# Reordering of the vector and scalar engine steps in the first gather stage, so that edge norms and attention dots interleave differently with the node pipeline

A Trainium2 kernel in raw Bass, reviewed for correctness before it was run.

## The reference

~~~python
import numpy as np
import jax
import jax.numpy as jnp
def _softmax(x, axis=-1):
    return jax.nn.softmax(x, axis=axis)
def _gelu(x):
    return jax.nn.gelu(x, approximate=True)
def _silu(x):
    return jax.nn.silu(x)
def _sigmoid(x):
    return jax.nn.sigmoid(x)
def _layernorm(x, axis=-1, eps=1e-05):
    m = jnp.mean(x, axis=axis, keepdims=True)
    v = jnp.var(x, axis=axis, keepdims=True)
    return (x - m) / jnp.sqrt(v + eps)
def _scatter_add(tgt, idx, src, axis=0):
    return tgt.at[idx].add(src)
def _segment_sum(src, seg, n):
    return jax.ops.segment_sum(src, seg, n)
kernel_name = 'mk_gnn_preln_d4_gnn_r64_074131'
def setup_inputs(seed: int=0):
    np.random.seed(seed)
    _w = jnp.asarray
    def _rec_inputs():
        import jax
        import jax.numpy as jnp
        _gk = jax.random.key(seed)
        x = -0.0005121 + 1.001 * jax.random.normal(jax.random.fold_in(_gk, 1), (100000, 32), jnp.float32)
        src = jax.random.randint(jax.random.fold_in(_gk, 2), (50000,), 0, 100000, jnp.int32)
        dst = jax.random.randint(jax.random.fold_in(_gk, 3), (50000,), 0, 100000, jnp.int32)
        _o = jnp.argsort(dst, stable=True)
        src = src[_o]
        dst = dst[_o]
        edge_type_86 = jax.random.randint(jax.random.fold_in(_gk, 13), (50000,), 0, 86, jnp.int32)
        return (x, src, dst, edge_type_86)
    x, src, dst, edge_type_86 = _rec_inputs()
    def _L0_gnn_setup():
        import jax, jax.numpy as jnp
        import numpy as np
        N = 100000
        F = 32
        E = 25000
        NEG_SLOPE = 0.2
        key = jax.random.key(seed)
        ks = jax.random.split(key, 6)
        x = jax.random.normal(ks[0], (N, F), dtype=jnp.float32)
        edge_index = jax.random.randint(ks[1], (2, E), 0, N, dtype=jnp.int32)
        scale = 1.0 / np.sqrt(F)
        W = jax.random.normal(ks[2], (F, F), dtype=jnp.float32) * scale
        att_src = jax.random.normal(ks[3], (F,), dtype=jnp.float32) * scale
        att_dst = jax.random.normal(ks[4], (F,), dtype=jnp.float32) * scale
        bias = jax.random.normal(ks[5], (F,), dtype=jnp.float32) * 0.01
        return {'x': x, 'edge_index': edge_index, 'W': W, 'att_src': att_src, 'att_dst': att_dst, 'bias': bias}
    _L0_gnn_all = _L0_gnn_setup()
    _L0_gnn_in = {k: v for k, v in _L0_gnn_all.items() if k in ('W', 'att_src', 'att_dst', 'bias')}
    del _L0_gnn_all
    def _L1_gnn_setup():
        import jax, jax.numpy as jnp
        import numpy as np
        N_NODES = 100000
        N_EDGES = 25000
        IN_C, HID_C, OUT_C = (32, 64, 32)
        def _sage_conv(x, src, dst, W_l, W_r, b, num_nodes):
            msg = x[src]
            agg = jax.ops.segment_sum(msg, dst, num_segments=num_nodes)
            deg = jax.ops.segment_sum(jnp.ones((src.shape[0],), dtype=x.dtype), dst, num_segments=num_nodes)
            mean = agg / jnp.maximum(deg, 1.0)[:, None]
            return mean @ W_l.T + x @ W_r.T + b
        key = jax.random.key(seed)
        ks = jax.random.split(key, 9)
        x = jax.random.normal(ks[0], (N_NODES, IN_C), dtype=jnp.float32)
        edge_index = jax.random.randint(ks[1], (2, N_EDGES), 0, N_NODES, dtype=jnp.int64)
        s1 = 1.0 / np.sqrt(IN_C)
        s2 = 1.0 / np.sqrt(HID_C)
        W1_l = jax.random.uniform(ks[2], (HID_C, IN_C), minval=-s1, maxval=s1, dtype=jnp.float32)
        W1_r = jax.random.uniform(ks[3], (HID_C, IN_C), minval=-s1, maxval=s1, dtype=jnp.float32)
        b1 = jax.random.uniform(ks[4], (HID_C,), minval=-s1, maxval=s1, dtype=jnp.float32)
        W2_l = jax.random.uniform(ks[5], (OUT_C, HID_C), minval=-s2, maxval=s2, dtype=jnp.float32)
        W2_r = jax.random.uniform(ks[6], (OUT_C, HID_C), minval=-s2, maxval=s2, dtype=jnp.float32)
        b2 = jax.random.uniform(ks[7], (OUT_C,), minval=-s2, maxval=s2, dtype=jnp.float32)
        return {'x': x, 'W1_l': W1_l, 'W1_r': W1_r, 'b1': b1, 'W2_l': W2_l, 'W2_r': W2_r, 'b2': b2, 'edge_index': edge_index}
    _L1_gnn_all = _L1_gnn_setup()
    _L1_gnn_in = {k: v for k, v in _L1_gnn_all.items() if k in ('W1_l', 'W1_r', 'b1', 'W2_l', 'W2_r', 'b2')}
    del _L1_gnn_all
    def _L2_gnn_setup():
        import jax, jax.numpy as jnp
        import numpy as np
        N_NODES = 100000
        N_RADIAL = 16
        N_CONICAL = 16
        key = jax.random.key(seed)
        k1, k2, k3, k4 = jax.random.split(key, 4)
        x = jax.random.normal(k1, (N_NODES, 32), dtype=jnp.float32)
        edge_index = jax.random.randint(k2, (2, 25000), 0, N_NODES, dtype=jnp.int32)
        W1 = jax.random.normal(k3, (32, 128), dtype=jnp.float32) * 0.1
        b1 = jnp.zeros((128,), dtype=jnp.float32)
        W2 = jax.random.normal(k4, (128, 32), dtype=jnp.float32) * 0.1
        b2 = jnp.zeros((32,), dtype=jnp.float32)
        return {'x': x, 'edge_index': edge_index, 'W1': W1, 'b1': b1, 'W2': W2, 'b2': b2}
    _L2_gnn_all = _L2_gnn_setup()
    _L2_gnn_in = {k: v for k, v in _L2_gnn_all.items() if k in ('W1', 'b1', 'W2', 'b2')}
    del _L2_gnn_all
    def _L3_gnn_setup():
        import jax, jax.numpy as jnp
        import numpy as np
        N_NODES = 50000
        N_EDGES = 12500
        INP_DIM = 32
        OUT_DIM = 32
        ATTN_DIM = 32
        NUM_RELS = 86
        NUM_BASES = 16
        GAMMA = 0.0
        key = jax.random.key(seed)
        ks = jax.random.split(key, 12)
        return {'h': jax.random.normal(ks[0], (N_NODES, INP_DIM), jnp.float32), 'weight': jax.random.normal(ks[1], (NUM_BASES, INP_DIM, OUT_DIM), jnp.float32), 'w_comp': jax.random.normal(ks[2], (NUM_RELS, NUM_BASES), jnp.float32), 'self_loop_weight': jax.random.normal(ks[3], (INP_DIM, OUT_DIM), jnp.float32), 'A1_w': jax.random.normal(ks[4], (ATTN_DIM, INP_DIM), jnp.float32), 'A1_b': jax.random.normal(ks[5], (ATTN_DIM,), jnp.float32), 'A2_w': jax.random.normal(ks[6], (ATTN_DIM, INP_DIM), jnp.float32), 'A2_b': jax.random.normal(ks[7], (ATTN_DIM,), jnp.float32), 'rel_emb': jax.random.normal(ks[8], (NUM_RELS, ATTN_DIM), jnp.float32), 'src': jax.random.randint(ks[9], (N_EDGES,), 0, N_NODES, jnp.int32), 'dst': jax.random.randint(ks[10], (N_EDGES,), 0, N_NODES, jnp.int32), 'etype': jax.random.randint(ks[11], (N_EDGES,), 0, NUM_RELS, jnp.int32)}
    _L3_gnn_all = _L3_gnn_setup()
    _L3_gnn_in = {k: v for k, v in _L3_gnn_all.items() if k in ('weight', 'w_comp', 'self_loop_weight', 'A1_w', 'A1_b', 'A2_w', 'A2_b', 'rel_emb')}
    del _L3_gnn_all
    return {'x': x, 'src': src, 'dst': dst, 'edge_type_86': edge_type_86, 'L0_gnn_W': _L0_gnn_in['W'], 'L0_gnn_att_src': _L0_gnn_in['att_src'], 'L0_gnn_att_dst': _L0_gnn_in['att_dst'], 'L0_gnn_bias': _L0_gnn_in['bias'], 'L1_gnn_W1_l': _L1_gnn_in['W1_l'], 'L1_gnn_W1_r': _L1_gnn_in['W1_r'], 'L1_gnn_b1': _L1_gnn_in['b1'], 'L1_gnn_W2_l': _L1_gnn_in['W2_l'], 'L1_gnn_W2_r': _L1_gnn_in['W2_r'], 'L1_gnn_b2': _L1_gnn_in['b2'], 'L2_gnn_W1': _L2_gnn_in['W1'], 'L2_gnn_b1': _L2_gnn_in['b1'], 'L2_gnn_W2': _L2_gnn_in['W2'], 'L2_gnn_b2': _L2_gnn_in['b2'], 'L3_gnn_weight': _L3_gnn_in['weight'], 'L3_gnn_w_comp': _L3_gnn_in['w_comp'], 'L3_gnn_self_loop_weight': _L3_gnn_in['self_loop_weight'], 'L3_gnn_A1_w': _L3_gnn_in['A1_w'], 'L3_gnn_A1_b': _L3_gnn_in['A1_b'], 'L3_gnn_A2_w': _L3_gnn_in['A2_w'], 'L3_gnn_A2_b': _L3_gnn_in['A2_b'], 'L3_gnn_rel_emb': _L3_gnn_in['rel_emb']}
def reference(x, src, dst, edge_type_86, L0_gnn_W, L0_gnn_att_src, L0_gnn_att_dst, L0_gnn_bias, L1_gnn_W1_l, L1_gnn_W1_r, L1_gnn_b1, L1_gnn_W2_l, L1_gnn_W2_r, L1_gnn_b2, L2_gnn_W1, L2_gnn_b1, L2_gnn_W2, L2_gnn_b2, L3_gnn_weight, L3_gnn_w_comp, L3_gnn_self_loop_weight, L3_gnn_A1_w, L3_gnn_A1_b, L3_gnn_A2_w, L3_gnn_A2_b, L3_gnn_rel_emb):
    import jax
    import jax.numpy as jnp
    def _L0_gnn_ref(x, edge_index, W, att_src, att_dst, bias):
        import jax, jax.numpy as jnp
        import numpy as np
        N = 100000
        F = 32
        E = 25000
        NEG_SLOPE = 0.2
        h = x @ W
        loops = jnp.arange(N, dtype=edge_index.dtype)
        src = jnp.concatenate([edge_index[0], loops])
        dst = jnp.concatenate([edge_index[1], loops])
        a_src = h @ att_src
        a_dst = h @ att_dst
        e = jax.nn.leaky_relu(a_src[src] + a_dst[dst], NEG_SLOPE)
        m = jax.ops.segment_max(e, dst, num_segments=N)
        ex = jnp.exp(e - m[dst])
        denom = jax.ops.segment_sum(ex, dst, num_segments=N)
        alpha = ex / denom[dst]
        out = jax.ops.segment_sum(alpha[:, None] * h[src], dst, num_segments=N)
        return out + bias
    def _L1_gnn_ref(x, W1_l, W1_r, b1, W2_l, W2_r, b2, edge_index):
        import jax, jax.numpy as jnp
        import numpy as np
        N_NODES = 100000
        N_EDGES = 25000
        IN_C, HID_C, OUT_C = (32, 64, 32)
        def _sage_conv(x, src, dst, W_l, W_r, b, num_nodes):
            msg = x[src]
            agg = jax.ops.segment_sum(msg, dst, num_segments=num_nodes)
            deg = jax.ops.segment_sum(jnp.ones((src.shape[0],), dtype=x.dtype), dst, num_segments=num_nodes)
            mean = agg / jnp.maximum(deg, 1.0)[:, None]
            return mean @ W_l.T + x @ W_r.T + b
        src, dst = (edge_index[0], edge_index[1])
        h = _sage_conv(x, src, dst, W1_l, W1_r, b1, N_NODES)
        h = jax.nn.relu(h)
        out = _sage_conv(h, src, dst, W2_l, W2_r, b2, N_NODES)
        return out
    def _L2_gnn_ref(x, edge_index, W1, b1, W2, b2):
        import jax, jax.numpy as jnp
        import numpy as np
        N_NODES = 100000
        N_RADIAL = 16
        N_CONICAL = 16
        radial = x[:, :N_RADIAL]
        conical = x[:, N_RADIAL:N_RADIAL + N_CONICAL]
        i, j = (edge_index[0], edge_index[1])
        rows = jnp.concatenate([i, j])
        cols = jnp.concatenate([j, i])
        neighbor_sum = jax.ops.segment_sum(conical[cols], rows, num_segments=N_NODES)
        deg = jax.ops.segment_sum(jnp.ones_like(rows, dtype=x.dtype), rows, num_segments=N_NODES)
        deg = jnp.clip(deg, 1.0)[:, None]
        agg = neighbor_sum / deg
        combined = jnp.concatenate([radial, agg], axis=1)
        h = jax.nn.relu(combined @ W1 + b1)
        out = h @ W2 + b2
        return out
    def _L3_gnn_ref(h, weight, w_comp, self_loop_weight, A1_w, A1_b, A2_w, A2_b, rel_emb, src, dst, etype):
        import jax, jax.numpy as jnp
        import numpy as np
        N_NODES = 50000
        N_EDGES = 12500
        INP_DIM = 32
        OUT_DIM = 32
        ATTN_DIM = 32
        NUM_RELS = 86
        NUM_BASES = 16
        GAMMA = 0.0
        E = src.shape[0]
        N = h.shape[0]
        x = h[src]
        y = h[dst]
        c = w_comp[etype]
        xb = jnp.einsum('ei,bio->ebo', x, weight)
        msg = jnp.einsum('eb,ebo->eo', c, xb)
        x_hat = x @ A1_w.T + A1_b
        y_hat = y @ A2_w.T + A2_b + rel_emb[etype]
        scale = jnp.sqrt(jnp.asarray(INP_DIM, h.dtype))
        a = jnp.tanh(jax.nn.relu(jnp.sum(x_hat * y_hat, axis=-1) / scale))
        a = jnp.where(a > GAMMA, a, jnp.zeros_like(a))
        nei = jax.ops.segment_sum(a[:, None] * msg, dst, num_segments=N)
        last_e = jax.ops.segment_max(jnp.arange(E, dtype=jnp.int32), dst, num_segments=N)
        last_e = jnp.clip(last_e, 0, E - 1)
        curr = h[src[last_e]] @ self_loop_weight
        in_deg = jax.ops.segment_sum(jnp.ones((E,), h.dtype), dst, num_segments=N)
        h_new = jnp.where((in_deg > 0)[:, None], nei + curr, jnp.zeros_like(nei))
        return jax.nn.relu(h_new)
    edge_index = jnp.stack([src, dst])
    h = jnp.maximum(_layernorm(x, axis=-1), 0.0)
    x = x + _L0_gnn_ref(h, edge_index, L0_gnn_W, L0_gnn_att_src, L0_gnn_att_dst, L0_gnn_bias)
    h = jnp.maximum(_layernorm(x, axis=-1), 0.0)
    x = x + _L1_gnn_ref(h, L1_gnn_W1_l, L1_gnn_W1_r, L1_gnn_b1, L1_gnn_W2_l, L1_gnn_W2_r, L1_gnn_b2, edge_index)
    h = jnp.maximum(_layernorm(x, axis=-1), 0.0)
    x = x + _L2_gnn_ref(h, edge_index, L2_gnn_W1, L2_gnn_b1, L2_gnn_W2, L2_gnn_b2)
    h = jnp.maximum(_layernorm(x, axis=-1), 0.0)
    x = x + _L3_gnn_ref(h, L3_gnn_weight, L3_gnn_w_comp, L3_gnn_self_loop_weight, L3_gnn_A1_w, L3_gnn_A1_b, L3_gnn_A2_w, L3_gnn_A2_b, L3_gnn_rel_emb, src, dst, edge_type_86)
    return x
_drawn_inputs = setup_inputs
def setup_inputs(seed=0):
    import zlib
    import numpy as np
    out = dict(_drawn_inputs(seed))
    spreads = {'L2_gnn_b1': (0.0, 0.1), 'L2_gnn_b2': (0.0, 0.1)}
    factors = {}
    for name, (base, spread) in spreads.items():
        noise = np.random.default_rng([zlib.crc32(name.encode()), seed]).standard_normal(out[name].shape)
        drawn = base * np.exp(spread * noise) if base else spread * noise
        out[name] = jnp.asarray(drawn.astype(out[name].dtype))
    for name, factor in factors.items():
        out[name] = (out[name] * factor).astype(out[name].dtype)
    return out
~~~

## The kernel before

This version passed the check below.

Parts that the change does not touch are left out, as marked.

~~~python
import concourse.bass as bass
from concourse import mybir
from contextlib import ExitStack
f32 = mybir.dt.float32
i32 = mybir.dt.int32
ALU = mybir.AluOpType
ACT = mybir.ActivationFunctionType
AX = mybir.AxisListType
P = 128
F = 32
N, E = 100000, 50000
C = 28
Q = C // 4
EC = 14
ET = EC * C
EPAD = P * ET
NC = 28
NT = NC * C
NPAD = P * NT
NTRASH = NPAD + P
PAIRS = EC // 2
CARRY = F + 1
OUTSIDE = 1 << 20
HID1, HID2 = 64, 128
CON = 16
CW = CON + 1
NREL, NB = 86, 16
RT = 3 * F + NB
EPS = 1e-5
NEG = -1.0e38
# ... lines 31 to 34 left out
def dve_norm(nc, dve, w, x, out, T, n, done=None, lo=0, hi=F, meanwhile=(None, None)):
# ... lines 36 to 50 left out
    if done is not None:
        last.then_inc(done, 1)
    else:
        dve.drain()
def act_norm(nc, act, w, T, n):
    act_square(nc, act, w, T, n)
    act_root(nc, act, w, T, n)
# ... lines 58 to 68 left out
class Norm:
    def __init__(self, nc, ctx, g, stage, T, norms):
        self.xc = ctx.enter_context(nc.sbuf_tensor(f"{stage}_xc", [P, T, F], f32))
        self.sq = ctx.enter_context(nc.sbuf_tensor(f"{stage}_sq", [P, T, F], f32))
        self.stat = ctx.enter_context(nc.sbuf_tensor(f"{stage}_stat", [P, 4, T], f32))
# ... lines 74 to 84 left out
class Ends:
    EARLY = 7
    def __init__(self, nc, ctx, g):
        self.g = g
        self.ring = ctx.enter_context(nc.sbuf_tensor("ends_ring", [P, 2, 2, C, F], f32))
        self.idx = ctx.enter_context(nc.sbuf_tensor("ends_idx", [P, 2, 2, C], i32))
# ... lines 91 to 102 left out
def stage_setup(nc, g, ends):
    with ExitStack() as ctx:
        sb = lambda name, shape, dt=f32: ctx.enter_context(nc.sbuf_tensor(name, shape, dt))
# ... lines 106 to 111 left out
        pw = ctx.enter_context(nc.psum_tensor("p_watt", [P, 512], f32))
        pa = ctx.enter_context(nc.psum_tensor("p_all", [P, 512], f32))
# ... lines 114 to 163 left out
        def _(dve):
# ... lines 165 to 174 left out
            nc.vector.tensor_tensor(g.same[:], dwf[:, 1, :], dwf[:, 0, :], ALU.is_equal)
            nc.vector.tensor_tensor(g.more[:], dwf[:, 1, :], dwf[:, 2, :], ALU.is_equal)
            dve.drain()
            nc.vector.tensor_scalar(g.end[:], g.more[:], -1.0, 1.0, ALU.mult, ALU.add)
            nc.vector.tensor_tensor_scan(g.pre[:], g.same[:], g.same[:], 1.0, ALU.mult, ALU.mult)
            nc.vector.tensor_tensor_scan(g.suf[:, ::-1], g.more[:, ::-1], g.more[:, ::-1], 1.0, ALU.mult, ALU.mult)
            nc.vector.tensor_scalar(endf[:], g.more[:], float(OUTSIDE), None, ALU.mult)
            dve.drain()
            nc.vector.tensor_tensor(endf[:], endf[:], dwf[:, 1, :], ALU.add)
# ... lines 184 to 214 left out
def stage_carry(nc, g, stage, parts, reverse=False, greatest=False):
    n = sum(p.shape[1] for p in parts)
    with ExitStack() as ctx:
        own = ctx.enter_context(nc.sbuf_tensor(f"{stage}_own", [P, n], f32))
        row = ctx.enter_context(nc.sbuf_tensor(f"{stage}_row", [n, P + 1], f32))
        cut = ctx.enter_context(nc.sbuf_tensor(f"{stage}_cut", [n, P], f32))
        pr = ctx.enter_context(nc.psum_tensor(f"{stage}_prow", [n, P], f32))
        pc = ctx.enter_context(nc.psum_tensor(f"{stage}_pcol", [P, n], f32))
        copied, turned, scanned, back = g.carry_sems
        g.carries += 1
        now = g.carries
        block = ctx.enter_context(nc.Block())
        @block.vector
        def _(dve):
            k = 0
            for part in parts:
                nc.vector.tensor_copy(own[:, k:k + part.shape[1]], part)
                k += part.shape[1]
            nc.vector.memset(row[:, P:P + 1] if reverse else row[:, 0:1], NEG if greatest else 0.0)
            if greatest:
                nc.vector.tensor_scalar(cut[:], g.preall[0:n, :], -NEG, NEG, ALU.mult, ALU.add)
            dve.drain().then_inc(copied, 1)
            dve.wait_ge(turned, now)
            if reverse:
                nc.vector.tensor_tensor_scan(row[:, 0:P][:, ::-1], g.sufall[0:n, ::-1], pr[:, ::-1], 0.0, ALU.mult, ALU.add)
            elif greatest:
                nc.vector.tensor_tensor_scan(row[:, 1:P + 1], cut[:], pr[:], NEG, ALU.add, ALU.max)
            else:
                nc.vector.tensor_tensor_scan(row[:, 1:P + 1], g.preall[0:n, :], pr[:], 0.0, ALU.mult, ALU.add)
            dve.drain().then_inc(scanned, 1)
            dve.wait_ge(back, now)
            nc.vector.tensor_copy((g.carry_back if reverse else g.carry)[:, 0:n], pc[:])
        @block.tensor
        def _(pe):
            pe.wait_ge(copied, now)
            nc.tensor.transpose(pr[:], own[:], g.ident[:]).then_inc(turned, 1)
            pe.wait_ge(scanned, now)
            nc.tensor.transpose(pc[:], row[:, 1:P + 1] if reverse else row[:, 0:P], g.ident[0:n, 0:n]).then_inc(back, 1)
def stage_first_gather(nc, g, ends):
    st = "s1"
    with ExitStack() as ctx:
        sb = lambda name, shape, dt=f32: ctx.enter_context(nc.sbuf_tensor(f"{st}_{name}", shape, dt))
        pb = lambda name: ctx.enter_context(nc.psum_tensor(f"{st}_{name}", [P, 1024], f32))
        S = lambda name: g.sem(f"{st}_{name}")
        w = Norm(nc, ctx, g, st, C, 12 * PAIRS)
        ring = ends.ring
        hedge = sb("h_edge", [P, 2 * C, F])
        dots = sb("dots", [P, 5, C])
        x0 = sb("x0", [P, 2, C, F])
        x1 = sb("x1", [P, 2, C, F])
        x2 = sb("x2", [P, 2, C, F])
        gt = sb("g", [P, 2, C, F])
        hd = sb("h_node", [P, 2, C, F])
        tsb = sb("h_T", [P, Q * P])
        hid = sb("hid_T", [P, 2, Q * P])
        pT, pW, pH, pG = pb("pT"), pb("pW"), pb("pH"), pb("pG")
        rows = ends.rows
        x0_here = [S("x0_here0"), S("x0_here1")]
        ring_free, h_edge_ready = S("ring_free"), S("h_edge_ready")
        h0_ready, h1_ready, turned, turned_sb = S("h0_ready"), S("h1_ready"), S("turned"), S("turned_sb")
        w_done, hid_done, hid_sb, gr_done = S("w_done"), S("hid_done"), S("hid_sb"), S("gr_done")
        x1_ready, x2_ready, stored, dense_free = S("x1_ready"), S("x2_ready"), S("stored"), S("dense_free")
        block = ctx.enter_context(nc.Block())
        GAT = 16 * 2 * C
        def norms_before(i, a):
            return i * 12 + (6 * a + 5)
        def cols(t, k, n=C * F):
            return t.rearrange("(p t) f -> p (t f)", p=P)[:, bass.ds(k * (C * F), n)]
        @block.sync
        def _(sp):
            def load_x(k, b):
                sp.dma_start(x0[:, b].rearrange("p t f -> p (t f)"), cols(g.x, k)).then_inc(x0_here[b], 16)
            sp.sem_inc(dense_free, 2)
            ends.load_idx(sp, 1, 1)
            for a in range(2):
                load_x(a, a)
            def turn(i, more):
                for a in range(2):
                    for m in range(2):
                        k, b = i * 4 + (2 * a + m), m
                        sp.wait_ge(x1_ready, k + 1)
                        sp.dma_start(cols(g.X1, k), x1[:, b].rearrange("p t f -> p (t f)")).then_inc(stored, 16)
                        if more or a == 0:
                            load_x(k + 2, b)
                        sp.wait_ge(x2_ready, k + 1)
                        sp.dma_start(cols(g.X2, k), x2[:, b].rearrange("p t f -> p (t f)")).then_inc(stored, 16)
                        sp.dma_start(cols(g.G, k), gt[:, b].rearrange("p t f -> p (t f)")).then_inc(stored, 16)
                        sp.wait_ge(stored, (k + 1) * 48)
                        sp.sem_inc(dense_free, 1)
                    if more:
                        sp.wait_ge(rows[a], i * GAT + GAT)
                        ends.load_idx(sp, i * 2 + (a + 2), a)
            with sp.Fori(0, PAIRS - 1) as i:
                turn(i, True)
            turn(PAIRS - 1, False)
        @block.gpsimd
        def _(pool):
            pool_wait(g, pool)
            ends.gather(pool, 0, range(Ends.EARLY, C))
            pool_wait(g, pool, (ends.idx_here[1], 32))
            ends.gather(pool, 1, range(C))
            with pool.Fori(1, PAIRS) as i:
                for a in range(2):
                    pool_wait(g, pool, (ends.idx_here[a], i * 32 + 32), (ring_free, i * 2 + (a + 1)))
                    ends.gather(pool, a, range(C))
        @block.vector
        def _(dve):
            def node_a(b, turn, n):
                dve.wait_ge(x0_here[b], turn * 16 + 16)
                dve_norm(nc, dve, w, x0[:, b], hd[:, 0], C, n, h0_ready)
                nc.vector.tensor_tensor(x0[:, b], x0[:, b], bc_tile(g.bias0[:], C), ALU.add)
                dve.drain()
            def node_b(k, b, n):
                dve.wait_ge(dense_free, k + 1)
                dve.wait_ge(w_done, k + 1)
                nc.vector.tensor_tensor(x1[:, b], x0[:, b], pW[:, 0:C * F].rearrange("p (t f) -> p t f", f=F), ALU.add)
                dve.drain().then_inc(x1_ready, 1)
                dve_norm(nc, dve, w, x1[:, b], hd[:, 1], C, n, h1_ready)
                nc.vector.tensor_tensor(x2[:, b], x1[:, b], bc_tile(g.b1out[:], C), ALU.add)
            def node_c(k, b):
                for half in range(2):
                    dve.wait_ge(gr_done, k * 2 + (half + 1))
                    pv = (pG, pH)[half][:, 0:C // 2 * 2 * F].rearrange("p (t c) -> p t c", c=2 * F)
                    ts = slice(half * (C // 2), (half + 1) * (C // 2))
                    nc.vector.tensor_tensor(x2[:, b, ts, :], x2[:, b, ts, :], pv[:, :, F:2 * F], ALU.add)
                    nc.vector.tensor_copy(gt[:, b, ts, :], pv[:, :, 0:F])
                dve.drain().then_inc(x2_ready, 1)
            def edge_norm(i, a, half, n):
                if half == 0:
                    dve.wait_ge(rows[a], i * GAT + GAT)
                    dve.wait_ge(ring_free, i * 2 + (a + 2))
                dve_norm(nc, dve, w, ring[:, a, half], hedge[:, half * C:(half + 1) * C, :], C, n)
            def edge_dots(c):
                for k, (half, v) in enumerate(((0, 0), (1, 1), (1, 2))):
                    nc.vector.tensor_tensor(w.xc[:], hedge[:, half * C:(half + 1) * C, :],
                                            bc_tile(g.watt[:, v, :], C), ALU.mult)
                    dve.drain()
                    nc.vector.tensor_reduce(dots[:, k, :], w.xc[:], AX.X, ALU.add)
                    dve.drain()
                nc.vector.tensor_tensor(dots[:, 3, :], dots[:, 0, :], dots[:, 1, :], ALU.add)
                dve.drain()
                nc.vector.scalar_tensor_tensor(out=g.e_edge[:, bass.ds(c * C, C)], in0=dots[:, 3, :], scalar=0.2,
                                               in1=dots[:, 3, :], op0=ALU.mult, op1=ALU.max)
                nc.vector.scalar_tensor_tensor(out=g.e_self[:, bass.ds(c * C, C)], in0=dots[:, 2, :], scalar=0.2,
                                               in1=dots[:, 2, :], op0=ALU.mult, op1=ALU.max)
                dve.drain().then_inc(h_edge_ready, 1)
            node_a(0, 0, 0)
            node_b(0, 0, 1)
            node_a(1, 0, 2)
            node_c(0, 0)
            node_b(1, 1, 3)
            node_a(0, 1, 4)
            node_c(1, 1)
            def step(i, a, more):
                c, k, n0 = i * 2 + a, i * 4 + (2 * a + 2), norms_before(i, a)
                node_b(k, 0, n0)
                node_a(1, c + 1, n0 + 1)
                edge_norm(i, a, 0, n0 + 2)
                node_c(k, 0)
                node_b(k + 1, 1, n0 + 3)
                if more:
                    node_a(0, c + 2, n0 + 4)
                edge_norm(i, a, 1, n0 + (5 if more else 4))
                edge_dots(c)
                node_c(k + 1, 1)
            with dve.Fori(0, PAIRS - 1) as i:
                for a in range(2):
                    step(i, a, True)
            step(PAIRS - 1, 0, False)
            edge_norm(PAIRS - 1, 1, 0, w.norms - 2)
            edge_norm(PAIRS - 1, 1, 1, w.norms - 1)
            edge_dots(EC - 1)
        @block.scalar
        def _(act):
            act.sem_inc(ring_free, 2)
            def bring(n):
                act.wait_ge(turned, n + 1)
                nc.scalar.copy(tsb[:], pT[:, 0:Q * P]).then_inc(turned_sb, 1)
            def hidden(k):
                for half in range(2):
                    act.wait_ge(hid_done, k * 2 + (half + 1))
                    nc.scalar.activation(hid[:, half, :], pH[:, 0:Q * P], ACT.Relu, bias=g.b1col[:, 0:1]).then_inc(hid_sb, 1)
            def keep_edges(c, a):
                act.wait_ge(h_edge_ready, c + 1)
                nc.scalar.copy(g.agg[:, bass.ds(c * C, C), :], hedge[:, 0:C, :])
                nc.scalar.copy(g.xd[:, bass.ds(c * C, C), :], ring[:, a, 1])
                act.drain().then_inc(ring_free, 1)
            act_norm(nc, act, w, C, 0)
            bring(0)
            act_norm(nc, act, w, C, 1)
            bring(1)
            act_norm(nc, act, w, C, 2)
            hidden(0)
            bring(2)
            act_norm(nc, act, w, C, 3)
            bring(3)
            act_norm(nc, act, w, C, 4)
            hidden(1)
            bring(4)
            def step(i, a, more):
                c, k, n0 = i * 2 + a, i * 4 + (2 * a + 2), norms_before(i, a)
                act_norm(nc, act, w, C, n0)
                bring(k * 2 + 1)
                act_norm(nc, act, w, C, n0 + 1)
                hidden(k)
                act_norm(nc, act, w, C, n0 + 2)
                bring(k * 2 + 2)
                act_norm(nc, act, w, C, n0 + 3)
                bring(k * 2 + 3)
                if more:
                    act_norm(nc, act, w, C, n0 + 4)
                hidden(k + 1)
                act_norm(nc, act, w, C, n0 + (5 if more else 4))
                if more:
                    bring(k * 2 + 4)
                keep_edges(c, a)
            with act.Fori(0, PAIRS - 1) as i:
                for a in range(2):
                    step(i, a, True)
            step(PAIRS - 1, 0, False)
            act_norm(nc, act, w, C, w.norms - 2)
            act_norm(nc, act, w, C, w.norms - 1)
            keep_edges(EC - 1, 1)
        @block.tensor
        def _(pe):
            def project(k):
                pe.wait_ge(h0_ready, k + 1)
                pe_quads(nc, pT, hd[:, 0], g.ident[:], Q, turned)
                pe.wait_ge(turned_sb, k * 2 + 1)
                for q in range(Q):
                    last = nc.tensor.matmul(pW[:, q * P:(q + 1) * P], tsb[:, q * P:(q + 1) * P], g.w0[:], start=True, stop=True)
                last.then_inc(w_done, 1)
            def second_layer(k):
                pe.wait_ge(h1_ready, k + 1)
                pe_quads(nc, pT, hd[:, 1], g.ident[:], Q, turned)
                pe.wait_ge(turned_sb, k * 2 + 2)
                for half in range(2):
                    if half:
                        pe.wait_ge(hid_sb, k * 2 + 1)
                    for s in range(Q):
                        r = half * Q + s
                        last = nc.tensor.matmul(pH[:, s * P:(s + 1) * P], g.w1r[:, r % 2, :],
                                                tsb[:, (r // 2) * P:(r // 2 + 1) * P], start=True, stop=True)
                    last.then_inc(hid_done, 1)
                for half in range(2):
                    pe.wait_ge(hid_sb, k * 2 + (half + 1))
                    for s in range(Q):
                        last = nc.tensor.matmul((pG, pH)[half][:, s * P:(s + 1) * P], hid[:, half, s * P:(s + 1) * P], g.w1gr[:],
                                                start=True, stop=True)
                    last.then_inc(gr_done, 1)
            project(0)
            with pe.Fori(0, NC - 1) as k:
                second_layer(k)
                project(k + 1)
            second_layer(NC - 1)
def stage_softmax(nc, g):
    with ExitStack() as ctx:
        sb = lambda name: ctx.enter_context(nc.sbuf_tensor(f"sm_{name}", [P, ET], f32))
        top, most, negcut, precut = sb("top"), sb("most"), sb("negcut"), sb("precut")
        with ExitStack() as inner:
            block = inner.enter_context(nc.Block())
            @block.vector
            def _(dve):
                nc.vector.tensor_scalar(negcut[:], g.same[:], -NEG, NEG, ALU.mult, ALU.add)
                nc.vector.tensor_scalar(precut[:], g.pre[:], -NEG, NEG, ALU.mult, ALU.add)
                nc.vector.tensor_tensor(top[:], g.e_edge[:], g.e_self[:], ALU.max)
                dve.drain()
                nc.vector.tensor_tensor_scan(most[:], negcut[:], top[:], NEG, ALU.add, ALU.max)
        stage_carry(nc, g, "sm_max", [most[:, ET - 1:ET]], greatest=True)
        with ExitStack() as inner:
            block = inner.enter_context(nc.Block())
            @block.vector
            def _(dve):
                nc.vector.scalar_tensor_tensor(out=most[:], in0=precut[:], scalar=g.carry[:, 0:1], in1=most[:],
                                               op0=ALU.add, op1=ALU.max)
                dve.drain()
                nc.vector.tensor_tensor(most[:], most[:], g.end[:], ALU.mult)
                dve.drain()
                nc.vector.tensor_tensor_scan(top[:, ::-1], g.more[:, ::-1], most[:, ::-1], 0.0, ALU.mult, ALU.add)
        stage_carry(nc, g, "sm_back", [top[:, 0:1]], reverse=True)
        less, raised = g.sem("sm_less"), g.sem("sm_raised")
        with ExitStack() as inner:
            block = inner.enter_context(nc.Block())
            @block.vector
            def _(dve):
                nc.vector.scalar_tensor_tensor(out=top[:], in0=g.suf[:], scalar=g.carry_back[:, 0:1], in1=top[:],
                                               op0=ALU.mult, op1=ALU.add)
                dve.drain()
                nc.vector.tensor_tensor(g.e_edge[:], g.e_edge[:], top[:], ALU.subtract)
                nc.vector.tensor_tensor(g.e_self[:], g.e_self[:], top[:], ALU.subtract).then_inc(less, 1)
                dve.wait_ge(raised, 2)
                nc.vector.tensor_tensor_scan(g.rden[:], g.same[:], g.e_edge[:], 0.0, ALU.mult, ALU.add)
                nc.vector.tensor_tensor(g.agg[:], g.agg[:], bc_feat(g.e_edge[:]), ALU.mult)
                dve.drain()
                for f in range(F):
                    nc.vector.tensor_tensor_scan(g.agg[:, :, f], g.same[:], g.agg[:, :, f], 0.0, ALU.mult, ALU.add)
            @block.scalar
            def _(act):
                act.wait_ge(less, 1)
                nc.scalar.activation(g.e_edge[:], g.e_edge[:], ACT.Exp).then_inc(raised, 1)
                nc.scalar.activation(g.e_self[:], g.e_self[:], ACT.Exp).then_inc(raised, 1)
        stage_carry(nc, g, "sm_sum", [g.agg[:, ET - 1, :], g.rden[:, ET - 1:ET]])
        with ExitStack() as inner:
            block = inner.enter_context(nc.Block())
            @block.vector
            def _(dve):
                nc.vector.scalar_tensor_tensor(out=g.rden[:], in0=g.pre[:], scalar=g.carry[:, F:F + 1], in1=g.rden[:],
                                               op0=ALU.mult, op1=ALU.add)
                dve.drain()
                nc.vector.tensor_tensor(g.rden[:], g.rden[:], g.e_self[:], ALU.add)
                dve.drain()
                nc.vector.reciprocal(g.rden[:], g.rden[:])
                dve.drain()
                nc.vector.tensor_tensor(g.e_self[:], g.e_self[:], g.rden[:], ALU.mult)
class Scatter:
    def __init__(self, nc, ctx, g, stage, width=F):
        self.rows = ctx.enter_context(nc.sbuf_tensor(f"{stage}_out_rows", [P, 2, C, width], f32))
        self.idx = ctx.enter_context(nc.sbuf_tensor(f"{stage}_out_idx", [P, 2, C], i32))
        self.idx_here, self.done, self.ready, self.free = g.scatter_sems
        self.n = g.scatters
        g.scatters += 1
    def wait_idx(self, eng, i, a):
        eng.wait_ge(self.idx_here[a], i * 16 + 16 * (PAIRS * self.n + 1))
    def wait_done(self, eng, i, a):
        eng.wait_ge(self.done[a], i * ONCE + ONCE * (PAIRS * self.n + 1))
    def wait_ready(self, eng, c):
        eng.wait_ge(self.ready, c + (EC * self.n + 1))
    def wait_free(self, eng, c):
        eng.wait_ge(self.free, c + (EC * self.n + 1))
ONCE = 16 * C
def sp_scatter(g, sp, s):
    def load(c, a):
        sp.dma_start(s.idx[:, a, :], g.end_index[:, bass.ds(c * C, C)]).then_inc(s.idx_here[a], 16)
    load(0, 0)
    load(1, 1)
    with sp.Fori(0, PAIRS - 1) as i:
        for a in range(2):
            s.wait_done(sp, i, a)
            sp.sem_inc(s.free, 1)
            load(i * 2 + (a + 2), a)
    for a in range(2):
        s.wait_done(sp, PAIRS - 1, a)
        sp.sem_inc(s.free, 1)
def pool_scatter(nc, g, pool, s, table):
    with pool.Fori(0, PAIRS) as i:
        for a in range(2):
            s.wait_idx(pool, i, a)
            s.wait_ready(pool, i * 2 + a)
            pool_wait(g, pool)
            for t in range(C):
                pool.indirect_dma_start(
                    out=table, out_offset=bass.IndirectOffsetOnAxis(ap=s.idx[:, a, t:t + 1], axis=0),
                    in_=s.rows[:, a, t, :], in_offset=None, bounds_check=NPAD - 1, oob_is_err=False,
                ).then_inc(s.done[a], 16)
def dve_true_sum(nc, dve, g, tmp, c, lo=0, hi=F):
    part = bass.ds(c * C, C)
    nc.vector.tensor_tensor(tmp, bc_tile(g.carry[:, lo:hi], C), bc_feat(g.pre[:, part], hi - lo), ALU.mult)
    dve.drain()
    nc.vector.tensor_tensor(tmp, tmp, g.agg[:, part, lo:hi], ALU.add)
    dve.drain()
def stage_scatter_x1(nc, g):
    st = "s2"
    with ExitStack() as ctx:
        w = Norm(nc, ctx, g, st, C, EC)
        s = Scatter(nc, ctx, g, st)
        z = ctx.enter_context(nc.sbuf_tensor("s2_z", [P, C, F], f32))
        hd = ctx.enter_context(nc.sbuf_tensor("s2_h_dst", [P, C, F], f32))
        tsb = ctx.enter_context(nc.sbuf_tensor("s2_z_T", [P, Q * P], f32))
        pT = ctx.enter_context(nc.psum_tensor("s2_pT", [P, 1024], f32))
        pW = ctx.enter_context(nc.psum_tensor("s2_pW", [P, 1024], f32))
# ... lines 585 to 611 left out
        def _(act):
            with act.Fori(0, PAIRS) as i:
                for a in range(2):
                    c = i * 2 + a
                    act_norm(nc, act, w, C, c)
                    act.wait_ge(turned, c + 1)
                    nc.scalar.copy(tsb[:], pT[:, 0:Q * P]).then_inc(turned_sb, 1)
# ... lines 619 to 632 left out
def stage_gather(nc, g, st, table, norm, lo=0, hi=F, beside=None, radial=None):
    K = hi - lo
    NORMS = 3 if radial is not None else 1
    with ExitStack() as ctx:
        w = Norm(nc, ctx, g, st, C, NORMS * EC) if norm else None
        sb = lambda name, shape, dt=f32: ctx.enter_context(nc.sbuf_tensor(f"{st}_{name}", shape, dt))
        ring = sb("ring", [P, 2, C, F])
        idx = sb("idx", [P, 2, C], i32)
        h = sb("h_src", [P, C, K]) if norm else None
        run = sb("running", [P, 2, C, K])
        if radial is not None:
# ... lines 644 to 690 left out
        def _(dve):
# ... lines 692 to 696 left out
            with dve.Fori(0, PAIRS) as i:
                for a in range(2):
# ... lines 699 to 710 left out
                    for f in range(K):
                        v = h[:, :, f] if norm else ring[:, a, :, lo + f]
                        nc.vector.tensor_tensor_scan(run[:, a, :, f], g.same[:, part], v, run[:, 1 - a, C - 1, f:f + 1],
                                                     ALU.mult, ALU.add)
# ... lines 715 to 718 left out
        def _(act):
            act.sem_inc(run_free, 2)
            with act.Fori(0, PAIRS) as i:
                for a in range(2):
                    c = i * 2 + a
                    for m in range(NORMS if norm else 0):
                        act_norm(nc, act, w, C, c * NORMS + m)
                    act.wait_ge(run_ready, c + 1)
                    nc.scalar.copy(g.agg[:, bass.ds(c * C, C), 0:K], run[:, a]).then_inc(run_free, 1)
class ClearTables:
    ROW = NTRASH * CW // P
    TURNS = PAIRS - 1
    STEP = ROW // (TURNS + 1)
    REST = ROW - TURNS * STEP
    def __init__(self, nc, ctx, g):
        assert self.ROW * P == NTRASH * CW
        self.nc, self.tables = nc, (g.sum_dst, g.sum_a, g.sum_b)
        self.zero = ctx.enter_context(nc.sbuf_tensor("zero", [P, self.REST], f32))
# ... lines 737 to 750 left out
class LateWeights:
    def __init__(self, nc, ctx, third_ctx, g):
        self.nc, self.g, self.n = nc, g, 0
        sb = lambda name, shape: ctx.enter_context(nc.sbuf_tensor(name, shape, f32))
        sb3 = lambda name, shape: third_ctx.enter_context(nc.sbuf_tensor(name, shape, f32))
# ... lines 756 to 759 left out
    def dve(self, dve):
# ... lines 761 to 764 left out
        for f in range(CON):
            nc.vector.tensor_tensor_scan(g.con[:, ::-1, f], g.more[:, ::-1], g.con[:, ::-1, f], 0.0, ALU.mult, ALU.add)
        dve.wait_ge(self.rel_loaded, 64)
        nc.vector.tensor_tensor(g.relrow[:, F:2 * F], g.relrow[:, F:2 * F], self.a2b[:], ALU.add)
# ... lines 769 to 793 left out
def stage_scatter_g(nc, g):
    st = "s4"
    with ExitStack() as ctx:
        sb = lambda name, shape: ctx.enter_context(nc.sbuf_tensor(f"{st}_{name}", shape, f32))
        pb = lambda name: ctx.enter_context(nc.psum_tensor(f"{st}_{name}", [P, 1024], f32))
        S = lambda name: g.sem(f"{st}_{name}")
# ... lines 800 to 814 left out
        def _(dve):
# ... lines 816 to 820 left out
            def back(c, a):
# ... lines 822 to 825 left out
                for half in range(2):
                    H = C // 2
# ... lines 828 to 843 left out
        def _(act):
# ... lines 845 to 848 left out
            def hidden(c):
                for half in range(2):
                    act.wait_ge(hid_done, c * 2 + (half + 1))
                    nc.scalar.activation(hid[:, half, :], pH[:, 0:Q * P], ACT.Relu, bias=g.b1col[:, 0:1]).then_inc(hid_sb, 1)
            act_norm(nc, act, w, C, 0)
            bring(0)
            with act.Fori(0, EC - 1) as c:
                act_norm(nc, act, w, C, c + 1)
                hidden(c)
                bring(c + 1)
# ... lines 859 to 884 left out
def stage_scatter_x2(nc, g):
    st = "s6"
    with ExitStack() as ctx:
        w = Norm(nc, ctx, g, st, C, EC)
        s = Scatter(nc, ctx, g, st)
        tmp = ctx.enter_context(nc.sbuf_tensor("s6_mean", [P, C, F], f32))
# ... lines 891 to 913 left out
        def _(act):
            with act.Fori(0, PAIRS) as i:
                for a in range(2):
                    act_norm(nc, act, w, C, i * 2 + a)
def stage_symmetric(nc, g):
    st = "s8"
    with ExitStack() as ctx:
        sb = lambda name, shape, dt=f32: ctx.enter_context(nc.sbuf_tensor(f"{st}_{name}", shape, dt))
        S = lambda name: g.sem(f"{st}_{name}")
# ... lines 923 to 931 left out
        pB = ctx.enter_context(nc.psum_tensor("s8_pB", [P, C * P], f32))
        pS = ctx.enter_context(nc.psum_tensor("s8_pS", [P, 512], f32))
# ... lines 934 to 940 left out
        PER = 16 * C
        LAG = 1
        @block.sync
        def _(sp):
# ... lines 945 to 949 left out
            for a in range(2):
                load_src(a, a)
                load(a, a)
            def turn(i, more):
                for a in range(2):
                    s.wait_done(sp, i, a)
                    sp.sem_inc(s.free, 1)
                    if more:
                        load(i * 2 + (a + 2), a)
                        sp.wait_ge(src_ready, i * 2 + (a + 1))
# ... lines 960 to 1059 left out
def stage_third_layer(nc, g):
    st = "s9"
    with ExitStack() as ctx:
        sb = lambda name, shape: ctx.enter_context(nc.sbuf_tensor(f"{st}_{name}", shape, f32))
        S = lambda name: g.sem(f"{st}_{name}")
        W = C * F
# ... lines 1066 to 1073 left out
        pb = lambda name, n=1: ctx.enter_context(nc.psum_tensor(f"{st}_{name}", [P, 512 * n], f32))
        pH, pO = [pb(f"pH{n}") for n in range(4)], pb("pO", 2)
        PARTS = ((0, 512), (512, W - 512))
# ... lines 1077 to 1080 left out
        TURNS = NC // 4
# ... lines 1082 to 1168 left out
        def _(pe):
# ... lines 1170 to 1178 left out
            def out(k, part):
# ... lines 1180 to 1184 left out
                return last
            def step(k, b, start=False, more=True):
                hidden(k, b, range(2, 6), start=start)
                if not start:
                    pe.wait_ge(out_sb, k)
                out(k, 0)
                hidden(k, b, range(6, 8), start=start)
                if more:
                    hidden(k + 1, 1 - b, range(2))
                out(k, 1).then_inc(out_done, 1)
            hidden(0, 0, range(2), start=True)
            step(0, 0, start=True)
            with pe.Fori(0, NC // 2 - 1) as i:
                step(i * 2 + 1, 1)
                step(i * 2 + 2, 0)
            step(NC - 1, 1, more=False)
def stage_relations(nc, g):
    st = "s10"
    with ExitStack() as ctx:
        sb = lambda name, shape, dt=f32: ctx.enter_context(nc.sbuf_tensor(f"{st}_{name}", shape, dt))
        pb = lambda name, n=1: ctx.enter_context(nc.psum_tensor(f"{st}_{name}", [P, 512 * n], f32))
        S = lambda name: g.sem(f"{st}_{name}")
# ... lines 1207 to 1227 left out
        GAT = 2 * ONCE
        D = C // 2
# ... lines 1230 to 1259 left out
        def _(dve):
# ... lines 1261 to 1267 left out
            def pairs(c, a, ds):
                for d in ds:
# ... lines 1270 to 1276 left out
                    nc.vector.tensor_reduce(msg[:, ts, :], bases[:, d % 2], AX.X, ALU.add)
            def messages(c, a, more):
                part = bass.ds(c * C, C)
                prod = bases[:, 0].rearrange("p t o b -> p (t o b)")[:, 0:C * F].rearrange("p (t f) -> p t f", f=F)
# ... lines 1281 to 1285 left out
                nc.vector.tensor_tensor(rel[:, a, :, 0:F], rel[:, a, :, 0:F], bc_feat(g.end[:, part]), ALU.mult)
                if more:
                    one_hot(c + 1)
                dve.wait_ge(squashed, c + 1)
# ... lines 1290 to 1318 left out
        def _(act):
# ... lines 1320 to 1322 left out
            def norm(c, k):
                act_norm(nc, act, w, C, c * 2 + k)
            def keep_rows(c, a):
                nc.scalar.copy(g.xd[:, bass.ds(c * C, C), :], ring[:, a, 1])
# ... lines 1327 to 1401 left out
def stage_scatter_out(nc, g):
    with ExitStack() as ctx:
        s = Scatter(nc, ctx, g, "s11")
        tmp = ctx.enter_context(nc.sbuf_tensor("s11_sum", [P, C, F], f32))
# ... lines 1406 to 1422 left out
def build(nc, A, stages=99, dbg=()):
# ... lines 1424 to 1432 left out
    dram = lambda name, shape, dt=f32: nc.dram_tensor(name, shape, dt, kind="ExternalOutput" if name in dbg else "Internal").ap()
# ... lines 1434 to 1436 left out
    with ExitStack() as ctx:
        g.sem = lambda name: ctx.enter_context(nc.semaphore(name))
        sb = lambda name, shape, dt=f32: ctx.enter_context(nc.sbuf_tensor(name, shape, dt))
# ... lines 1440 to 1447 left out
        g.agg = sb("agg", [P, ET, F])
        g.same, g.more, g.end = (sb(n, [P, ET]) for n in ("same_as_before", "same_as_after", "is_last"))
        g.pre, g.suf = sb("same_from_start", [P, ET]), sb("same_to_end", [P, ET])
        g.deg, g.rdeg = sb("deg", [P, ET]), sb("rdeg", [P, ET])
# ... lines 1452 to 1456 left out
        sb1 = lambda name, shape: first_weights.enter_context(nc.sbuf_tensor(name, shape, f32))
# ... lines 1458 to 1460 left out
        with ExitStack() as attention:
            g.e_edge, g.e_self = (attention.enter_context(nc.sbuf_tensor(n, [P, ET], f32)) for n in ("e_edge", "e_self"))
# ... lines 1463 to 1468 left out
            g.rden = attention.enter_context(nc.sbuf_tensor("rden", [P, ET], f32))
# ... lines 1470 to 1483 left out
        with ExitStack() as con:
            g.con = con.enter_context(nc.sbuf_tensor("conical_dst", [P, ET, CON], f32))
# ... lines 1486 to 1498 left out
def kernel(x, src, dst, edge_type_86, L0_gnn_W, L0_gnn_att_src, L0_gnn_att_dst, L0_gnn_bias, L1_gnn_W1_l, L1_gnn_W1_r,
# ... lines 1500 to 1513 left out
    T = lambda a: np.ascontiguousarray(np.asarray(a).T)
# ... lines 1515 to 1528 left out
    A = {k: nc.dram_tensor(f"in_{k}", a.shape, mybir.dt.from_np(a.dtype), kind="ExternalInput").ap() for k, a in arrays.items()}
    A["out"] = nc.dram_tensor("out_x", (NPAD, F), f32, kind="ExternalOutput").ap()
# ... lines 1531 to 1536 left out
~~~

## The change

Each step of `stage_first_gather` handles one edge chunk and two node tiles, with the vector, scalar and tensor engines passing norms and projections between them. The change spreads the two edge norms and `edge_dots` between the node phases, so that vector work fills the time in which the tensor and scalar engines finish a projection or a hidden layer. The scalar engine's list of norms, copies and hidden layers is reordered to match. Norm numbers are reassigned so that both engines still count six norms per full step and five in the last.

~~~diff
--- before.py
+++ after.py
@@ -366,17 +366,17 @@
             node_a(0, 1, 4)
             node_c(1, 1)
             def step(i, a, more):
                 c, k, n0 = i * 2 + a, i * 4 + (2 * a + 2), norms_before(i, a)
-                node_b(k, 0, n0)
-                node_a(1, c + 1, n0 + 1)
-                edge_norm(i, a, 0, n0 + 2)
+                edge_norm(i, a, 0, n0)
+                node_b(k, 0, n0 + 1)
+                node_a(1, c + 1, n0 + 2)
+                edge_norm(i, a, 1, n0 + 3)
                 node_c(k, 0)
-                node_b(k + 1, 1, n0 + 3)
+                node_b(k + 1, 1, n0 + 4)
+                edge_dots(c)
                 if more:
-                    node_a(0, c + 2, n0 + 4)
-                edge_norm(i, a, 1, n0 + (5 if more else 4))
-                edge_dots(c)
+                    node_a(0, c + 2, n0 + 5)
                 node_c(k + 1, 1)
             with dve.Fori(0, PAIRS - 1) as i:
                 for a in range(2):
                     step(i, a, True)
@@ -413,22 +413,22 @@
             bring(4)
             def step(i, a, more):
                 c, k, n0 = i * 2 + a, i * 4 + (2 * a + 2), norms_before(i, a)
                 act_norm(nc, act, w, C, n0)
+                act_norm(nc, act, w, C, n0 + 1)
                 bring(k * 2 + 1)
-                act_norm(nc, act, w, C, n0 + 1)
+                act_norm(nc, act, w, C, n0 + 2)
                 hidden(k)
-                act_norm(nc, act, w, C, n0 + 2)
+                act_norm(nc, act, w, C, n0 + 3)
                 bring(k * 2 + 2)
-                act_norm(nc, act, w, C, n0 + 3)
+                act_norm(nc, act, w, C, n0 + 4)
                 bring(k * 2 + 3)
+                keep_edges(c, a)
                 if more:
-                    act_norm(nc, act, w, C, n0 + 4)
+                    act_norm(nc, act, w, C, n0 + 5)
                 hidden(k + 1)
-                act_norm(nc, act, w, C, n0 + (5 if more else 4))
                 if more:
                     bring(k * 2 + 4)
-                keep_edges(c, a)
             with act.Fori(0, PAIRS - 1) as i:
                 for a in range(2):
                     step(i, a, True)
             step(PAIRS - 1, 0, False)
~~~

## The check

The check is the build for the chip, then a run in the instruction-level simulator with its race detector on. The run must end, and the outputs must be finite and agree with the reference within bounds. The ways it can end:

A. it passes
B. a data race: two accesses to the same memory (SBUF, PSUM or DRAM) that nothing orders, a PSUM bank conflict among them
C. a semaphore race: a wait that different increments can meet, or an increment or clear that is not ordered with a wait and can change what the wait sees
D. deadlock or hang: instructions wait on each other for ever, whether the build finds the cycle, the simulator stops, or the run times out
E. NaN or inf turns up in an output or on the way
F. wrong values: finite, but they differ from the reference by more than the check allows
G. a read of memory that was never written or still holds another tile's data, or an access out of bounds
H. the build refuses the kernel: no space, an operand or instruction that the hardware rules do not allow, or a check of the builder such as low-precision accumulation
I. the chip stops the program with an error

## The review, before the run

**Norm numbering.** `norms_before(i, a)` is 12i + 6a + 5. A full step now uses n0 to n0+5 on the vector engine: edge 0, `node_b`, `node_a`, edge 1, `node_b`, `node_a`. The scalar engine calls `act_norm` with the same six numbers in the same order. The last step starts at 77 and uses 77 to 81. The tail uses `w.norms - 2` = 82 and 83. The counts agree.

**Deadlock, with k = 2c+2.**
- `node_b(k)` needs `w_done` ≥ k+1, hence `bring(2k)`, which ends the previous scalar step or is `bring(4)` in the prologue.
- Norm n0+2 comes after `bring(2k+1)`, which needs only the `h1_ready` from `node_b(k)`.
- Norm n0+3 comes after `hidden(k)`, which needs only the tensor engine and the scalar engine's own `hid_sb`.
- `node_b(k+1)` needs `bring(2k+2)`, which follows n0+3, already served by the vector engine.
- `keep_edges` waits for `h_edge_ready`. `edge_dots` now precedes norm n0+5 on the vector side, as `keep_edges` does on the scalar side.
- `node_c(k+1, 1)` needs `hidden(k+1)`, which follows n0+5.
- The early `edge_norm` needs `ring_free` ≥ c+2, which is two initial counts plus chunks 0 to c-1. That is met inside the previous scalar step.
- Gather c needs only `keep_edges(c-2)` and an index load that SP issues after tile 2c-3. No cycle appears.

**Buffers shared between engines.**
- `hd[:, 0]`: each `node_a` still follows the `w_done` wait for the projection that read it.
- `hd[:, 1]`, `pH`, `pG`: each `node_b` still follows the previous `node_c` and its `gr_done` waits.
- `pW`: the next `project` waits for an `h0_ready` issued after `node_b` read it.
- - `tsb`, `pT`, `hid`: the tensor engine's order plus `turned` and `turned_sb`, and for `hid` `hid_done` and `hid_sb`, cover them.
- `hedge`: it is rewritten only after the `ring_free` wait at half 0, and half 1 follows on the same engine.
- `ring`: it is released by `act.drain().then_inc(ring_free, 1)` after both readers.
- `x2[:, 1]`: written un-drained in `node_b`, but the drains in `edge_dots` precede `node_c`, also when `more` is false.
- `x0`, `x1`, `gt`: SP's waits are untouched.

**The vector engine against itself on `w.xc`.** This place deserves the least trust. `edge_dots` uses the norm's scratch: `nc.vector.tensor_tensor(w.xc[:], hedge[...], ..., ALU.mult)`. Before the change it followed `edge_norm`, which passes no `done` and so ends in `dve.drain()`. It now follows `node_b(k + 1, 1, n0 + 4)`, whose norm passes `h1_ready` and so ends in `last.then_inc(done, 1)` with no drain.

The body of `dve_norm` is not shown, but its last instruction almost certainly builds `out` from the centred `w.xc`. Only the `x2` addition stands between that read and the new write of `w.xc`, and it neither waits nor drains. Nothing that the vector engine waits on covers the completion of `last`.

Elsewhere in the visible code a drain separates such pairs. `edge_dots` drains after each reduce before rewriting `w.xc`, and `bases[:, d % 2]` alternates buffers. After `node_b` the old code always ran another norm. That norm must first compute its statistic, presumably with a drain, before it writes `w.xc`.

The Trainium skill's VectorE page says the measured same-engine hazard is a read after a write. This pair is a write after a read, which an in-order engine and the simulator would execute with the right values. Whether the race detector accepts program order for it is the open question. The read by `act_square` is ordered, because the norm cannot finish before the square is consumed.

**Values, space, initialisation.** No allocation, shape or arithmetic changes. `dots` and `hedge` are written before they are read.

Chances: A 0.42, B 0.49, C 0.02, D 0.04, E 0.005, F 0.015, G 0.005, H 0.003, I 0.002.

Forecast: B

## The result

The version failed with a data race.

~~~text
RaceCondition: Single-core race (core 0)
WRITE(s1_xc) without proper synchronization with prior op READ(s1_xc) which is DVE instruction #99, but this WRITE is only synchronized with DVE instructions through #98.
Prior Instruction I-1244 : DVE TensorScalarPtr out=[dt.float32@s1_h_node_set+896:[[1792, 128], [1, 896]]] in=[dt.float32@s1_xc_set:[[896, 128], [1, 896]], 0, dt.float32@s1_stat_set+84:[[112, 128], [1, 28], [0, 32]]] op0=AluOpType.max reverse0=False op1=AluOpType.mult reverse1=False apply_transpose=False is_tensor_scalar_addr=False is_scalar_tensor_tensor=True is_tensor_tensor_scan=False negate_second_output=False  update:S[s1_h1_ready]++1
Current Instruction I-1246 : DVE TensorTensor out=[dt.float32@s1_xc_set:[[896, 128], [1, 896]]] in=[dt.float32@s1_h_edge_set:[[1792, 128], [1, 896]], dt.float32@watt_set:[[96, 128], [0, 28], [1, 32]]] op=AluOpType.mult 
~~~

## The repair

A later version passed the same check. Against the failing version:

~~~diff
--- before.py
+++ after.py
@@ -339,18 +339,19 @@
                     nc.vector.tensor_tensor(x2[:, b, ts, :], x2[:, b, ts, :], pv[:, :, F:2 * F], ALU.add)
                     nc.vector.tensor_copy(gt[:, b, ts, :], pv[:, :, 0:F])
                 dve.drain().then_inc(x2_ready, 1)
             def edge_norm(i, a, half, n):
                 if half == 0:
                     dve.wait_ge(rows[a], i * GAT + GAT)
                     dve.wait_ge(ring_free, i * 2 + (a + 2))
                 dve_norm(nc, dve, w, ring[:, a, half], hedge[:, half * C:(half + 1) * C, :], C, n)
             def edge_dots(c):
+                dve.drain()
                 for k, (half, v) in enumerate(((0, 0), (1, 1), (1, 2))):
                     nc.vector.tensor_tensor(w.xc[:], hedge[:, half * C:(half + 1) * C, :],
                                             bc_tile(g.watt[:, v, :], C), ALU.mult)
                     dve.drain()
                     nc.vector.tensor_reduce(dots[:, k, :], w.xc[:], AX.X, ALU.add)
                     dve.drain()
                 nc.vector.tensor_tensor(dots[:, 3, :], dots[:, 0, :], dots[:, 1, :], ALU.add)
                 dve.drain()
                 nc.vector.scalar_tensor_tensor(out=g.e_edge[:, bass.ds(c * C, C)], in0=dots[:, 3, :], scalar=0.2,
~~~

## Why

**The fault.** In the new order the vector engine's `step` runs `node_b(k + 1, 1, n0 + 4)` and then `edge_dots(c)`. The norm inside `node_b` is `dve_norm(nc, dve, w, x1[:, b], hd[:, 1], C, n, h1_ready)`. Because it passes a `done` semaphore, it ends in `last.then_inc(done, 1)`. The other branch, `dve.drain()`, is skipped.

**The prior instruction.** The message shows what `last` is: a scalar_tensor_tensor that reads `s1_xc` and `s1_stat`, writes `s1_h_node` at offset 896, and updates `s1_h1_ready`. Each row of `h_node` holds 2 × 28 × 32 = 1792 elements, so offset 896 is `hd[:, 1]`. That identifies the norm as the one in `node_b`. It is DVE instruction #99.

**The current instruction.** It writes all of `s1_xc`, reading `h_edge` from offset 0 and `watt` from offset 0. This is the first turn of the loop in `edge_dots`, with half = 0 and v = 0: `nc.vector.tensor_tensor(w.xc[:], ...)`. Between I-1244 and I-1246 there is room for one instruction, which fits the `x2` addition that ends `node_b`.

**Why nothing orders them.** Between #99 and this write the vector engine has neither a drain nor a wait. Its known completions stop at #98, as the message says. The increment on `h1_ready` tells the tensor engine that #99 is done; the vector engine never waits on it here. The write of `s1_xc` is therefore unordered with the read, and the checker does not accept program order on the vector engine as enough.

**Why the earlier version passed.** There `edge_dots` directly followed `edge_norm(i, a, 1, ...)`, which passes no `done` and so ends in `dve.drain()`. Each `node_b` was followed in `step` by another norm. The earlier version passed with `node_b` directly before a norm, so that succession is accepted; the lines inside `dve_norm` that make it so are left out.

**The repair.** Its single added line is the `dve.drain()` at the top of `edge_dots`. It waits for #99 and for the `x2` addition before the first write of `w.xc`. No other line changes, and the new step order stays. The drain supplies the missing order, so it cures the fault the checker named. In the tail, where `edge_norm(PAIRS - 1, 1, 1, w.norms - 1)` precedes `edge_dots(EC - 1)`, the norm has already drained, so there the added drain orders nothing new.

Two moves made the pair: the second edge norm no longer stands directly before `edge_dots`, and in full steps `edge_dots` now stands before the last `node_a`, which ends in a drain. The other moves and the renumbered norms passed the same check unchanged once the drain was in. The scalar engine's new order has nothing to do with the message.

**Not settled.** The message does not say in which trip of the loop it arose. The failing run shows no wrong value, and what the drain costs in time is not shown. Giving `edge_dots` a scratch tensor of its own would also separate the two accesses, if space allows (not run).

## On a chip

Harm looks unlikely, though no run above shows it: the write comes one whole vector instruction after the read on the same engine. The Trainium skill's page "VectorE: DVE Perf Modes" measures staleness between two instructions of one engine only for a read after a write, and finds it gone with one intervening DVE op. It gives no measurement of a write by one instruction after a read by an earlier one, so this is an inference from that page and from the order of the code.

## The review in hindsight

The review chose B and named the place: the first write of `w.xc` in `edge_dots` against the undrained read in the norm of `node_b`. The step that decided it was comparing the two endings of `dve_norm`, `last.then_inc(done, 1)` against `dve.drain()`, and asking which one now precedes `edge_dots`. Its guess that `last` reads `w.xc` is confirmed by the message.

It left "Whether the race detector accepts program order for it is the open question" and gave A 0.42. The printed code could have narrowed that. In the loop of `edge_dots`, the drains after the first two `tensor_reduce` calls guard nothing but the next write of `w.xc`, since `dots` is first read after the loop. That is a write-after-read pair on one engine, drained in a version that passed. The review cited those drains as separating such pairs, but did not note that they guard nothing else.

## What to carry to other kernels

When steps on one engine are reordered, check every earlier instruction that no drain or wait yet covers, not just the last one of the new predecessor, against what the successor issues before its own first drain, for every shared scratch buffer, writes after reads included. A helper that ends in a drain in one mode and in a semaphore increment in the other gives its successor different guarantees; the increment orders nothing for an engine that waits neither on it nor on something that follows from it. The race detector used here rejected a write after a read on the vector engine with no drain or wait between, even with another instruction in the middle.
